# A change to a kernel

A Trainium2 kernel in raw Bass. Each change is traced through the code before it is run; then its result is given, and at the end why.

## The inputs

From the reference program:

~~~python
kernel_name = 'mk_flamingo_gated_d2_seqx_r4_414dc5'
~~~

The reference program's inputs, by name, type and shape:

~~~text
x: float32 [8, 112, 256]
ctx_768: float32 [8, 375, 192]
g_xattn: float32 [2]
g_ffn: float32 [2]
L0_xattn_Wq: float32 [256, 256]
L0_xattn_bq: float32 [256]
L0_xattn_Wk: float32 [192, 256]
L0_xattn_bk: float32 [256]
L0_xattn_Wv: float32 [192, 256]
L0_xattn_bv: float32 [256]
L0_xattn_Wo: float32 [256, 256]
L0_xattn_bo: float32 [256]
L0_ffn_ln_gamma: float32 [256]
L0_ffn_ln_beta: float32 [256]
L0_ffn_abel_w: float32 [256, 256]
L0_ffn_abel_b: float32 [256]
L0_ffn_moe_gate_w: float32 [256, 8]
L0_ffn_moe_gate_b: float32 [8]
L0_ffn_ew1: float32 [8, 256, 512]
L0_ffn_eb1: float32 [8, 512]
L0_ffn_ew2: float32 [8, 512, 256]
L0_ffn_eb2: float32 [8, 256]
L0_ffn_gens: float32 [3, 256, 256]
L0_ffn_gc_w: float32 [512, 1]
L0_ffn_gc_b: float32 [1]
L1_xattn_Wq: float32 [256, 1024]
L1_xattn_Wk: float32 [192, 1024]
L1_xattn_Wv: float32 [192, 1024]
L1_xattn_Wo: float32 [1024, 256]
L1_xattn_bo: float32 [256]
L1_xattn_q_down: float32 [256, 32]
L1_xattn_q_up: float32 [32, 1024]
L1_xattn_q_alpha: float32 [1]
L1_xattn_k_down: float32 [192, 32]
L1_xattn_k_up: float32 [32, 1024]
L1_xattn_k_alpha: float32 [1]
L1_xattn_v_down: float32 [192, 32]
L1_xattn_v_up: float32 [32, 1024]
L1_xattn_v_alpha: float32 [1]
L1_xattn_o_down: float32 [1024, 32]
L1_xattn_o_up: float32 [32, 256]
L1_xattn_o_alpha: float32 [1]
L1_xattn_Wk_ipa: float32 [192, 1024]
L1_xattn_Wv_ipa: float32 [192, 1024]
L1_ffn_Wg_s: float32 [512, 256]
L1_ffn_Wu_s: float32 [512, 256]
L1_ffn_Wd_s: float32 [256, 512]
L1_ffn_Wg: float32 [8, 512, 256]
L1_ffn_Wu: float32 [8, 512, 256]
L1_ffn_Wd: float32 [8, 256, 512]
L1_ffn_Wr: float32 [8, 256]
L1_ffn_rb: float32 [8]
~~~

## The kernel

This version passes the check below. Parts that the changes do not touch are left out, as marked.

~~~python
from contextlib import ExitStack
import concourse.bass as bass
from concourse import mybir
F32 = mybir.dt.float32
F16 = mybir.dt.float16
U32 = mybir.dt.uint32
ALU = mybir.AluOpType
ACT = mybir.ActivationFunctionType
AX = mybir.AxisListType
B, S, C = 8, 112, 256
KV, CKV = 375, 192
H = 16
# ... lines 13 to 15 left out
T = B * S
HT = T // 2
E = 8
FF = 512
NM = FF // 128
WS = 64.0
CLAMP = 10000.0
EPS = 1e-5
IPA = 4
ORG = KV - IPA
RANK = 32
HS = 16.0
OS = 16.0
NP = H // 2
SQ, DEG = 2, 8
# ... lines 31 to 39 left out
STAGE_N = 3072
# ... lines 41 to 45 left out
SLOTS = 128
NT = (2 * T - E) // SLOTS + E
STEPS = B + NT
PIECE = 512
PIECES = 6
PIECES0 = 4
CUTS0 = E * PIECES0
# ... lines 53 to 58 stand in the diff
        self.width = H * dim
        self.tiles = self.width // 128
# ... lines 61 to 97 left out
def build(nc, a, out):
    ctx = ExitStack()
    with ctx:
        def sb(name, shape, dt=F32):
            return ctx.enter_context(nc.sbuf_tensor(name, shape, dt))
        def sem(name):
            return ctx.enter_context(nc.semaphore(name))
        X = sb("X", [S, B, C])
        Y = sb("Y", [S, B, C])
# ... lines 107 to 110 left out
        ST = sb("ST", [128, 2, STAGE_N])
        W0 = sb("W0", [128, 2, PA0_N], F16)
# ... lines 113 to 128 left out
        qflat = qz[:, :, :, :, :].rearrange("p a q h n -> p (a q h n)")
# ... lines 130 to 135 left out
        sums = sb("sums", [S, 2, H])
        rinv = sb("rinv", [S, H])
        tg = sb("tg", [S, 4])
        tgs = sb("tgs", [S, 4])
# ... lines 140 to 145 left out
        m8 = sb("m8", [S, B, 8])
        i8 = sb("i8", [S, B, 8], U32)
        i8f = sb("i8f", [S, B, 8])
        w12 = sb("w12", [S, 4, B])
# ... lines 150 to 159 left out
        SP2 = ctx.enter_context(nc.psum_tensor("sp", [128, 2, 512], F32))
# ... lines 161 to 163 left out
        SB_, TB_, OBK, GB = pb[0:2], pb[2:4], pb[4:6], pb[6:8]
        w1_dram = nc.dram_tensor("w1_scratch", [128, 2, 8 * 1024], F16).ap()
# ... lines 166 to 172 stand in the diff
        VF = V[:, :, :, :, :].rearrange("p a b c d -> p (a b c d)")
        AB = VF[0:S, 7168:7168 + 2 * B * C].bitcast(F32).rearrange("p (b c) -> p b c", b=B)
        junk = qflat[0:S, 7168 - 4 * C:7168].bitcast(F32).rearrange("p (b c) -> p b c", b=2)
        def factors(home):
# ... lines 177 to 180 left out
        ZF = ZA[:, :, :].rearrange("p b c -> p (b c)")
        cut_in = ZF[:, 0:2 * PIECE].rearrange("p (a n) -> p a n", a=2)
        cut_out = ZF[:, 2 * PIECE:4 * PIECE].bitcast(F16).rearrange("p (a q n) -> p a q n", a=2, q=2)
        zeros = W1[:, 0, 0:2 * C].bitcast(F32)
        W1F = W1[:, :, :].rearrange("p q n -> p (q n)")
        cF = cT[:, :, :, :].rearrange("p q k n -> p (q k n)")
        BLK = E * PIECE
# ... lines 188 to 190 left out
        for home, q, c, n in EARLY + LATE:
# ... lines 192 to 195 left out
        for home, q, c, n in HOMES0:
# ... lines 197 to 203 left out
        ys = ST1[:, 2304:2304 + 2 * C].rearrange("p (a n) -> p a n", a=2)
        high0, high1 = ST[:, 0, 1536:3072], ST[:, 1, 1536:3072]
        hf0 = high0[:, 0:2 * FF].rearrange("p (a n) -> p a n", a=2)
        ys0 = high0[:, 2 * FF:2 * FF + 2 * C].rearrange("p (a n) -> p a n", a=2)
# ... lines 208 to 211 left out
        old0 = [W0[:, q, 0:1024] for q in range(2)]
        merge_at = [ZF[:, 0:1024], WKV0[:, :, :].rearrange("p a n -> p (a n)").bitcast(F32)]
        spare = ZF[:, 1024:2048].bitcast(F16)
        merge_cut = [[spare[:, 0:1024], spare[:, 1024:2048]], old0]
# ... lines 216 to 222 stand in the diff
        below16 = rs(0, S // 2).bitcast(F16)
        all16 = rs(56, S // 2).bitcast(F16)
# ... lines 225 to 229 left out
        used, base, upto = rs(340, E), rs(348, E), rs(356, E)
# ... lines 231 to 234 left out
        slot, slot_u = rs(708, 16), rs(724, 16).bitcast(U32)
        share = rs(740, 2 * B).rearrange("p (j b) -> p j b", j=2)
# ... lines 237 to 242 stand in the diff
            return W0[:, q, o + k * n:o + (k + 1) * n]
        def row(name, q):
            o, n = ROW[name]
            return RW[0:1, q, o:o + n]
        def bc(ap, shape):
            return ap.broadcast_to(shape)
        names = """x_in small_in ident_set ones_col const_set ones_set below_set eyes_set
# ... lines 250 to 261 stand in the diff
                s_mm1 mx_done1 exp_done1 t_mm1 hi_done1 lo_done1 pv_mm1 g_mm1 g_hi1 g_free1 r_done1 o_rd1
                ipa_patch1 ipa_sc1 ipa_z1 ipa_m1 ipa_e1 ipa_s1 ipa_r1 ipa_pn1 vi_in0 vi_in1
                rt_mm_0 rt_lg_0 rt_m8_0 rt_i8_0 rt_sm_0 rt_act_0 f_mm_0 f_act_0 f_dve_0
                rt_mm_1 rt_lg_1 rt_m8_1 rt_i8_1 rt_sm_1""".split():
# ... lines 266 to 283 left out
        for k in range(2):
            for g in range(2):
                c0, c1 = g * 4 * KV, (g + 1) * 4 * KV
# ... lines 287 to 291 left out
        LORA_CHUNKS = len(lora_parts)
        chunks1 = []
        for j, (c0, w, dst) in enumerate(lora_parts):
            rows = slice(2 * RANK, 3 * RANK) if j < 2 else slice(RANK, 2 * RANK)
            chunks1.append((3 * RANK, w, a["lora"][:, c0:c0 + w], dst, [(rows, 0, w, dst[rows, :])], []))
        def context_cut(dst, j):
            hi = dst[:, 0, j * 2048:(j + 1) * 2048]
            return hi, [(slice(0, 128), 0, 1024, dst[:, 1, j * 2048:j * 2048 + 1024]),
                        (slice(K2, 128), 1024, 1024, hi[K2:128, 1024:2048])]
        for j, name in enumerate(("ki", "vi")):
            chunks1.append((128, 2048, a["w1" + name], *context_cut(WI1, j), []))
        chunks = chunks0 + chunks1
# ... lines 304 to 310 stand in the diff
            for n in range(first, last):
                if F0 + 2 <= n < F0 + LORA_CHUNKS:
                    sp.wait_ge(s["chunk_lo"], n - 1)
                elif n >= STAGES:
# ... lines 315 to 318 left out
        NAMES = "qkvo"
        def factor_pairs(p):
            name, c0 = NAMES[p // 4], p % 4 * 512
# ... lines 322 to 356 left out
        def merge_lo(dve, h):
            dve.wait_ge(s["merge_hi"], h + 1)
            hi, lo = merge_cut[h % 2]
            rows = slice(0, 128)
            if h in (3, 5):
                rows, lo = slice(K2, 128), hi
# ... lines 363 to 386 left out
        def cut_hi(act, n):
            rows, cols, src, hi, lo, lora = chunks[n]
            chunk_arrived(act, n)
            act.activation(hi, staged(n, 0, cols), ACT.Copy,
                           scale=WS if n not in plain else 1.0).then_inc(s["chunk_hi"], 1)
# ... lines 392 to 394 left out
        def cut_lo(dve, n, j):
            part, c0, w, dst = lo_pieces(n)[j]
            if j == 0:
                dve.wait_ge(s["chunk_hi"], n + 1)
            x = dve.scalar_tensor_tensor(dst, staged(n, c0, w)[part], WS if n not in plain else 1.0,
                                         chunks[n][3][part, c0:c0 + w], ALU.mult, ALU.subtract)
            if j == len(lo_pieces(n)) - 1:
                x.then_inc(s["chunk_lo"], 1)
# ... lines 403 to 443 left out
        def turn_tensor(pe, r, src, ready):
            for n, (k, g) in enumerate(GROUPS):
                i = 4 * r + n
                if k == 0:
                    pe.wait_ge(*ready[g])
                if i >= 2:
                    pe.wait_ge(s["ln_tlo"], i - 1)
                for j in range(4):
                    mm = pe.transpose(turn_bank(r, i)[:, j * S:(j + 1) * S], src[:, 4 * g + j, k * 128:(k + 1) * 128],
                                      identf[0:S, 0:S])
                mm.then_inc(s["ln_tmm"], 1)
# ... lines 455 to 474 left out
        def counts(L):
            F, U = len(L.front), len(L.front) + len(L.out)
# ... lines 477 to 508 left out
        def front_done(L, bv, bs, which):
            F, U, _, _ = counts(L)
# ... lines 511 to 906 left out
                pool.tensor_scalar(whole, whole, WS, None, ALU.mult).then_inc(s["cut_up"], 1)
# ... lines 908 to 911 left out
                pool.tensor_copy(hi, whole).then_inc(s["cut_hi"], 1)
            else:
                pool.wait_ge(s["cut_hi"], n + 1)
                pool.tensor_tensor(lo, whole, hi, ALU.subtract).then_inc(s["cut_lo"], 1)
# ... lines 916 to 1040 left out
        def router_tensor(pe, l, turned):
            name, bias = ("gate", "gate_b") if l == 0 else ("router1", "rb")
            pe.wait_ge(s["ln_tlo"], turned)
            for b in range(B):
                dst = pb[4][0:S, b * E:(b + 1) * E]
# ... lines 1046 to 1053 left out
        def router_scalar(act, l):
# ... lines 1055 to 1057 left out
            else:
                act.wait_ge(s["rt_mm_1"], 1)
                act.activation(lg[:, :, :], pb[4][0:S, 0:B * E].rearrange("p (b e) -> p b e", b=B), ACT.Sigmoid,
                               scale=1.0 / WS).then_inc(s["rt_lg_1"], 1)
# ... lines 1062 to 1080 left out
        GATE, UP, XB, HB2, YB = pb[0:2], pb[2:4], pb[4], pb[5], pb[6:8]
        def rows(t):
# ... lines 1083 to 1087 left out
        def ranks_gpsimd(pool):
            pool.memset(all16, 1.0).then_inc(s["rank_set"], 1)
            pool.memset(oh16[:, 16, :], 0.0).then_inc(s["rank_set"], 1)
            pool.iota(full, [[SLOTS, 7]], base=0, channel_multiplier=0, allow_small_or_imprecise_dtypes=True)\
                .then_inc(s["rank_set"], 1)
            pool.iota(number, [[1, NT]], base=0, channel_multiplier=0, allow_small_or_imprecise_dtypes=True)\
                .then_inc(s["rank_set"], 1)
            pool.iota(expert, [[0, 1]], base=0, channel_multiplier=1, allow_small_or_imprecise_dtypes=True)\
# ... lines 1096 to 1101 stand in the diff
        def earlier_vector(dve):
            dve.wait_ge(s["ident_set"], 6)
            dve.tensor_tensor(earlier, bc(iota8[:, :].unsqueeze(2), [S, E, E]), bc(iota8[:, :].unsqueeze(1), [S, E, E]),
                              ALU.is_gt).then_inc(s["rank_cleared"], 1)
# ... lines 1106 to 1112 stand in the diff
            else:
                dve.tensor_scalar(tgs[:, 3:4], tg[:, 3:4], 1.0 / (WS * HS), None, ALU.mult)\
                   .then_inc(s["rank_cleared"], 1)
# ... lines 1116 to 1127 left out
            if l == 0:
                dve.tensor_tensor(w12[:, 2, :], m8[:, :, 0], m8[:, :, 1], ALU.subtract).then_inc(sm, 1)
                dve.wait_ge(s["rt_act_0"], 1)
                dve.tensor_scalar(w12[:, 1, :], w12[:, 0, :], -1.0, 1.0, ALU.mult, ALU.add).then_inc(sm, 1)
# ... lines 1132 to 1138 stand in the diff
            dve.tensor_tensor(several[:, :, 0:7], bc(counts_.unsqueeze(2), [S, E, 7]),
                              bc(full.unsqueeze(1), [S, E, 7]), ALU.is_gt).then_inc(done, 1)
            dve.wait_ge(done, d0 + 1)
            dve.tensor_reduce(used, several[:, :, 0:7], AX.X, ALU.add).then_inc(done, 1)
# ... lines 1143 to 1157 left out
            dve.tensor_copy(slot_u, slot).then_inc(s["slot_set"], 1)
# ... lines 1159 to 1165 left out
            dve.tensor_scalar(owner_i, owner, float(E - 1), None, ALU.min).then_inc(s["owner_set"], 1)
            if l == 0:
                dve.tensor_scalar(owner, owner, float(E - 1), None, ALU.min).then_inc(s["sel_set"], 1)
                dve.wait_ge(s["sel_set"], 1)
                dve.scalar_tensor_tensor(sel[:, :, :], bc(owner[0:E * NM, :].unsqueeze(1), [E * NM, NM, NT]), float(NM),
                                         bc(unit[:, :].unsqueeze(2), [E * NM, NM, NT]), ALU.mult, ALU.add)\
                   .then_inc(s["sel_set"], 1)
                dve.wait_ge(s["sel_set"], 2)
                dve.tensor_scalar(sel[:, :, :], sel[:, :, :], expert, None, ALU.is_equal).then_inc(s["sel_set"], 1)
                dve.tensor_scalar(sel16, owner[0:E, :], expert[0:E], HS, ALU.is_equal, ALU.mult)\
# ... lines 1176 to 1188 stand in the diff
            pe.wait_ge(s["bias_set"], 1)
            pe.wait_ge(s["sel_set"], 4)
            pe.matmul(pb[1][:, 0:NM * NT], b1T[:, :], sel[:, :, :].rearrange("p m i -> p (m i)"), start=True, stop=True)\
              .then_inc(s["bias_mm"], 1)
        def bias_vector(dve):
            dve.wait_ge(s["bias_mm"], 1)
            dve.tensor_copy(b1T[:, :], pb[0][0:E * NM, 0:128]).then_inc(s["bias_set"], 1)
            dve.wait_ge(s["bias_mm"], 2)
            dve.tensor_copy(tile_bias, pb[1][:, 0:NM * NT]).then_inc(s["bias_set"], 1)
        def tiles0_tensor(pe):
# ... lines 1199 to 1206 stand in the diff
                mm.then_inc(s["x_mm"], 1)
            def up(i):
# ... lines 1209 to 1225 left out
            def down(i):
# ... lines 1227 to 1229 left out
                dst = YB[i % 2][:, 0:C]
# ... lines 1231 to 1261 left out
        def cut_x0_vector(dve, i):
            dve.wait_ge(s["x_hi"], i + 1)
            dve.scalar_tensor_tensor(xsT0[:, i % 3, 1, :, :], XB[:, 0:C].rearrange("p (k n) -> p k n", k=2), 1.0,
                                     xsT0[:, i % 3, 0, :, :], ALU.mult, ALU.subtract).then_inc(s["x_lo"], 1)
# ... lines 1266 to 1282 stand in the diff
                    act.wait_ge(s["up_mm0"], i + 1)
                    if i >= 2:
                        act.wait_ge(s["h_lo"], i - 1)
                    for m in range(NM):
                        x = act.activation(hf0[:, i % 2, m * SLOTS:(m + 1) * SLOTS],
# ... lines 1288 to 1297 stand in the diff
        def tiles0_vector(dve):
            for i in range(2):
                cut_x0_vector(dve, i)
            for i in range(NT + 1):
                if i + 2 < NT:
                    cut_x0_vector(dve, i + 2)
                if i < NT:
# ... lines 1305 to 1308 left out
                    dve.tensor_scalar(hi, hf0[:, i % 2, :], HS, None, ALU.mult).then_inc(s["h_hi"], 1)
                    dve.wait_ge(s["h_hi"], i + 1)
                    dve.scalar_tensor_tensor(hTs0[:, i % 2, 1, :, :].rearrange("p k n -> p (k n)"), hf0[:, i % 2, :],
                                             HS, hi, ALU.mult, ALU.subtract).then_inc(s["h_lo"], 1)
                expm_vector(dve, units_beside(i))
                for p in PRODUCTS[i]:
# ... lines 1315 to 1357 stand in the diff
                    rows_in(3)
                if i + 4 < NT:
# ... lines 1360 to 1364 left out
        def tiles_tensor(pe):
# ... lines 1366 to 1391 left out
            def turn_h(t):
# ... lines 1393 to 1395 left out
                for m in range(NM):
                    mm = pe.transpose(HB2[:, m * SLOTS:m * SLOTS + rows(t)], hfs[0:rows(t), t % 2, m * 128:(m + 1) * 128],
                                      identf[0:rows(t), 0:rows(t)])
                mm.then_inc(s["h_mm"], 1)
# ... lines 1400 to 1407 stand in the diff
            def down(t):
                pe.wait_ge(s["h_lo"], NT + t + 1)
                if t >= 2:
                    pe.wait_ge(s["y_rd"], NT + t - 1)
                i = 0
                for k in range(NM):
                    for qa, qb in PARTS:
                        mm = pe.matmul(YB[t % 2][0:rows(t), 0:C], hTs[:, t % 2, qa, k, 0:rows(t)],
# ... lines 1416 to 1418 left out
            for t in range(STEPS + 2):
                if t < STEPS:
                    up(t)
                if t == 0:
# ... lines 1423 to 1428 stand in the diff
                    down(t - 2)
                for u in rows_ahead(t)[1:]:
                    turn_x(u)
        def tiles_scalar(act):
# ... lines 1433 to 1439 left out
            def cut_x(t):
                i = t - B
                act.wait_ge(s["x_mm"], NT + i + 1)
                if i >= 2:
                    act.wait_ge(s["up_mm2"], t - 1)
                act.activation(xsT[:, t % 2, 0, :, :], XB[:, 0:C].rearrange("p (k n) -> p k n", k=2), ACT.Copy)\
                   .then_inc(s["x_hi"], 1)
# ... lines 1447 to 1460 stand in the diff
                        act.wait_ge(s["h_f"], t - 1)
                    act.activation(sgs[0:rows(t), t % 2, :], GATE[t % 2][0:rows(t), :], ACT.Silu, scale=1.0 / WS)\
                       .then_inc(s["gate_act"], 1)
                if 1 <= t <= STEPS:
# ... lines 1465 to 1474 stand in the diff
                    dve.wait_ge(s["gate_act"], t + 1)
                    dve.wait_ge(s["up_mm2"], t + 1)
# ... lines 1477 to 1487 left out
                for u in rows_ahead(t):
                    dve.wait_ge(s["x_hi"], NT + u - B + 1)
                    dve.scalar_tensor_tensor(xsT[:, u % 2, 1, :, :], XB[:, 0:C].rearrange("p (k n) -> p k n", k=2), 1.0,
                                             xsT[:, u % 2, 0, :, :], ALU.mult, ALU.subtract).then_inc(s["x_lo"], 1)
                if 2 <= t < B + 2:
                    u = t - 2
# ... lines 1494 to 1524 stand in the diff
                    dst = home[:, 0:n * BLK].rearrange("p (c m) -> p c m", c=n)[:, :, e * PIECE:(e + 1) * PIECE]
                    sp.dma_start(dst, cut_dram[e + 1, :, q, c:c + n, :]).then_inc(s["routed_in"][1], 16)
        def tiles_sync(sp):
            sp.dma_start(SW, cut_dram[0, :, :, :, :]).then_inc(s["shared_in"][0], 16)
            weights_sync(sp, LATE)
            sp.wait_ge(s["scattered"], 16 * 4 * B)
            for i in range(NT):
# ... lines 1532 to 1540 stand in the diff
        for _ in range(SQ):
            EU += [("turn", g, 0) for g in range(3)] + [("square", g, 0) for g in range(3)]
        EU += [("turn", 0, 0), ("turn", 1, 0), ("pair", 1, 0), ("pair", 0, 0)]
        KEPT = [n for n, (kind, g, t) in enumerate(EU) if kind == "square" or (kind == "horner" and t == 1)]
        HORNER = 3 * (DEG - 1)
# ... lines 1546 to 1550 left out
        def expm_tensor(pe, units):
            for n in units:
                kind, g, t = EU[n]
                bank = exp_bank(n)
                if n == 0:
                    pe.wait_ge(s["e_lo"], 4)
                    pe.wait_ge(s["eyes_set"], 1)
                if kind == "pair":
                    pe.wait_ge(s["e_lo"], 4 + n)
                elif HORNER <= n < HORNER + 3:
                    pe.wait_ge(s["e_lo"], 4 + HORNER)
                elif n >= 2:
                    pe.wait_ge(s["e_lo"], 4 + n - (1 if n < HORNER else 2))
                if kind == "turn":
                    last = [i for i, k in enumerate(KEPT) if k < n and EU[k][1] == g][-1]
                    pe.wait_ge(s["e_f"], 6 + last + 1)
                    for c in range(2):
                        for m in range(2):
                            mm = pe.transpose(bank[:, c * 256 + m * 128:c * 256 + (m + 1) * 128],
                                              RF[:, g, m, c * 128:(c + 1) * 128], identf[:, :])
                else:
                    left = BT if kind == "horner" else RT
                    right = 2 if kind == "pair" else g
                    for m in range(2):
                        i = 0
                        for k in range(2):
                            if kind == "horner" and k == 1:
                                c0 = m * 256 + m * 128
                                pe.matmul(bank[:, c0:c0 + 128], eyes[:, 0, :], eyes[:, t - 1, :],
                                          start=False, stop=False)
                            for qa, qb in PARTS:
                                mm = pe.matmul(bank[:, m * 256:(m + 1) * 256], left[:, qa, g, k, m * 128:(m + 1) * 128],
                                               R16[:, qb, right, k, :], start=(i == 0), stop=(i == 5))
                                i += 1
                mm.then_inc(s["e_mm"], 1)
        GT = VF[:, 7168:7168 + 3072].bitcast(F32).rearrange("p (g n) -> p g n", g=3)
        def expm_first_scalar(act):
            act.wait_ge(s["e_in"], 32)
            act.activation(BT[:, 0, :, :, :].rearrange("p g k n -> p g (k n)"), GT, ACT.Copy,
                           scale=WS / 2 ** SQ).then_inc(s["e_hi"], 1)
# ... lines 1591 to 1625 left out
        def expm_vector(dve, units):
            for n in units:
# ... lines 1628 to 1635 left out
                dve.scalar_tensor_tensor(part[:, 1, :, :], src, unit_scale(n), part[:, 0, :, :], ALU.mult,
                                         ALU.subtract).then_inc(s["e_lo"], 1)
                if n == 22:
# ... lines 1639 to 1647 stand in the diff
            for b in range(B):
# ... lines 1649 to 1657 left out
        def gate_abel_vector(dve):
            dve.tensor_tensor(gam[:, 2, :], gam[:, 2, :], gam[:, 3, :], ALU.add).then_inc(s["mix"], 1)
            dve.wait_ge(s["mix"], 1)
            dve.wait_ge(s["f_act_0"], B)
            for b in range(B):
                if b >= 2:
                    dve.wait_ge(s["mix"], 1 + b - 2 + 1)
                dve.tensor_tensor_reduce(junk[:, b % 2, :], AB[:, b, :], gam[:, 2, :], 1.0, 0.0, ALU.mult,
                                         ALU.add, zz[:, 0, b:b + 1]).then_inc(s["mix"], 1)
        def residual_abel_vector(dve):
            dve.tensor_tensor(Y[:, :, :], Y[:, :, :], AB[:, :, :], ALU.add).then_inc(s["mix"], 1)
            dve.wait_ge(s["mix"], B + 2)
            dve.scalar_tensor_tensor(X[:, :, :].rearrange("p b c -> p (b c)"), Y[:, :, :].rearrange("p b c -> p (b c)"),
                                     tg[:, 1:2], X[:, :, :].rearrange("p b c -> p (b c)"), ALU.mult, ALU.add)\
               .then_inc(s["mix"], 1)
            dve.wait_ge(s["mix"], B + 3)
# ... lines 1674 to 1677 left out
        def mix_vector(dve):
            done = B + 3
# ... lines 1680 to 1694 left out
            dve.tensor_tensor(zz[:, 0, :], zz[:, 0, :], zz[:, 2, :], ALU.add).then_inc(s["mix"], 1)
            dve.wait_ge(s["f_act_0"], B + 1)
            dve.tensor_scalar(zz[:, 2, :], zz[:, 1, :], tg[:, 1:2], None, ALU.mult).then_inc(s["mix"], 1)
# ... lines 1698 to 1707 left out
        FFN0 = 2 + B
# ... lines 1709 to 1711 left out
        def _(sp):
# ... lines 1713 to 1718 left out
            chunks_sync(sp, 0, NC0)
# ... lines 1720 to 1727 stand in the diff
            pieces_stored(sp, CUTS0)
            for e in range(E):
                for home, q, c, n in HOMES0:
                    dst = home[:, 0:n * BLK].rearrange("p (c m) -> p c m", c=n)[:, :, e * PIECE:(e + 1) * PIECE]
# ... lines 1732 to 1739 stand in the diff
            for q, part in enumerate((vi_sb, vi_sb2)):
# ... lines 1741 to 1745 left out
            sp.wait_ge(s["g_free1"], G_ALL[1] - 2 * len(layers[1].out))
# ... lines 1747 to 1753 stand in the diff
            pool.wait_ge(s["below_set"], 1)
            pool.memset(zeros, 0.0).then_inc(s["zero_set"], 1)
# ... lines 1756 to 1782 left out
        def _(act):
# ... lines 1784 to 1794 left out
            act.wait_ge(s["e_lo"], 1)
# ... lines 1796 to 1803 stand in the diff
            ipa_scalar(act)
# ... lines 1805 to 1814 left out
        def _(dve):
# ... lines 1816 to 1833 left out
            affine(dve, 0, SPLIT_AT, s["ffn"])
            turn_vector(dve, 1)
            earlier_vector(dve)
# ... lines 1837 to 1851 stand in the diff
            expm_vector(dve, range(HORNER, len(EU)))
            turn_vector(dve, 2)
            cut_lo(dve, F0 + LORA_CHUNKS + 1, 1)
# ... lines 1855 to 1862 left out
            norm_vector(dve, 4, X, Y)
# ... lines 1864 to 1870 stand in the diff
            turn_tensor(pe, 0, Y, halves_of(0))
            pe.wait_ge(s["ln_tlo"], 4)
            pe.wait_ge(s["chunk_lo"], NC0)
# ... lines 1874 to 1877 left out
            turn_tensor(pe, 1, Z, [(s["ffn"], 2), (s["ffn_rest"], 2)])
# ... lines 1879 to 1889 stand in the diff
            ipa_tensor(pe)
            turn_tensor(pe, 3, Y, halves_of(3))
# ... lines 1892 to 1960 left out
~~~

## The check

Each version is built for the chip and then run in the instruction-level simulator with its race detector on. The run must end, and the outputs must be finite and agree with the reference within bounds. A version can fail by a data race, a semaphore race, a deadlock, NaN or inf, wrong values, a read of memory that it has not written, or a refusal by the build. The simulator fills memory that was never written with NaN and refuses most reads of bytes that still belong to an earlier tile.

## Change 1, to the kernel above

~~~diff
--- before.py
+++ after.py
@@ -53,6 +53,8 @@
 CUTS = CUTS0 + (E + 1) * PIECES
 FIRST_LAYER = 48
 HEAD = 12
+JUNK = T
+WLOW = 2048.0
 class Layer:
     def __init__(self, index, dim):
         self.index, self.dim = index, dim
@@ -166,7 +168,7 @@
         cut0_dram = nc.dram_tensor("cut_scratch0", [E, 128, 2, PIECES0, PIECE], F16).ap()
         cut_dram = nc.dram_tensor("cut_scratch", [E + 1, 128, 2, PIECES, PIECE], F16).ap()
         xs_dram = nc.dram_tensor("slots_in", [NT * SLOTS, C], F32).ap()
-        ys_dram = nc.dram_tensor("slots_out", [NT * SLOTS, C], F32).ap()
+        sum_dram = [nc.dram_tensor(f"sums{l}", [T + SLOTS, C], F32).ap() for l in range(2)]
         vi_dram = nc.dram_tensor("vi_scratch", [B * IPA, 2, 1024], F16).ap()
         kT = [[KT[:, (2 * p + q) * 3000:(2 * p + q + 1) * 3000].rearrange("p (t k) -> p t k", t=8)
                for q in range(2)] for p in range(2)]
@@ -216,7 +218,6 @@
         back0 = VF[0:S, 0:2 * B * C].bitcast(F32).rearrange("p (b n) -> p b n", b=B)
         sgs = ZF[:, 0:2 * FF].rearrange("p (a n) -> p a n", a=2)
         hfs = ZF[:, 2 * FF:4 * FF].rearrange("p (a n) -> p a n", a=2)
-        back = qflat[0:S, 0:2 * B * C].bitcast(F32).rearrange("p (b n) -> p b n", b=B)
         RS = wdTA[:, :, :].rearrange("p a n -> p (a n)").bitcast(F32)
         def rs(at, n):
             return RS[0:S, at:at + n]
@@ -237,6 +238,16 @@
         sel16, expert = rs(784, 12).bitcast(F16)[0:E, 0:NT], rs(797, 1)[0:E * NM]
         tile_bias = RS[:, 800:800 + NM * NT]
         unit = sb("unit", [E * NM, NM])
+        bounds = sb("bounds", [S, NT + 1])
+        lane = sb("lane", [S, SLOTS], F16)
+        token = sb("token", [S, 16], F16)
+        spare_row = sb("spare_row", [128, 1])
+        tile_no, weight_rest = sb("tile_no", [S, 16]), sb("weight_rest", [S, 16])
+        place, weight_hi, weight_lo = (sb(n, [S, 16], F16) for n in ("place", "weight_hi", "weight_lo"))
+        slot_weight = sb("slot_weight", [128, NT])
+        slot_empty = sb("slot_empty", [128, NT])
+        slot_row = sb("slot_row", [128, NT], U32)
+        table_homes = [(high1.bitcast(F16), W0[:, 0, :]), (qflat, qflat[:, 2736:3744])]
         sel = sb("sel", [E * NM, NM, NT])
         def w0(name, q, k):
             o, n = PA0[name]
@@ -250,12 +261,13 @@
             tanh_done lora_scale
             merge_mm merge_added merge_hi merge_lo w1_in chunk_hi chunk_lo
             ln_stats ln_aggr ln_small ln_sqrt ln_norm ln_tmm ln_thi ln_tlo
-            cut_up cut_hi cut_lo zero_set zero_out rank_set rank_cleared oh_set rank_mm rank owner_set slot_set
-            scattered sel_set bias_mm bias_set up_mm0 h_act0 moe_row gate_mm gate_act up_mm2 h_f h_mm h_hi h_lo y_mm y_rd x_mm x_hi x_lo
+            cut_up cut_hi cut_lo zero_set zero_out rank_set rank_cleared oh_set rank_mm rank owner_set slot_set table table_mm table_set
+            added0 added1 sum_set
+            scattered sel_set bias_mm bias_set up_mm0 h_act0 gate_mm gate_act up_mm2 h_f h_mm h_hi h_lo y_mm y_rd x_mm x_hi x_lo
             ipa_mm ipa_hi ipa_lo ipa_stored ipa_ctx ffn ffn_rest mix halves1""".split()
         s = {n: sem(n) for n in names}
         for n, count in (("piece_in", 2), ("piece_out", 2), ("merge_in", 2), ("merge_out", 2), ("shared_in", 1), ("routed_in", 2), ("xs_in", 3),
-                         ("ys_out", 2), ("back_in", B)):
+                         ("sum_in", 2)):
             s[n] = [sem(f"{n}{i}") for i in range(count)]
         s["chunk_in"] = [sem(f"chunk_in{i}") for i in range(STAGES)]
         for n in """s_mm0 qz_done0 mx_done0 clip_done0 exp_done0 t_mm0 hi_done0 pv_mm0 g_mm0 g_hi0 g_free0 r_done0 o_rd0
@@ -304,7 +316,8 @@
         F0 = len(chunks0)
         def staged(n, c0, w):
             if F0 <= n < F0 + LORA_CHUNKS:
-                return ST[0:chunks[n][0], (n - F0) % 2, 1536 + c0:1536 + c0 + w]
+                home = merge_at[1] if (n - F0) % 2 else high0
+                return home[0:chunks[n][0], c0:c0 + w]
             o = (n % STAGES) * CHUNK_N + c0
             return flat[0:chunks[n][0], o:o + w]
         def chunks_sync(sp, first, last):
@@ -1096,6 +1109,14 @@
                 .then_inc(s["rank_set"], 1)
             pool.iota(unit[:, :], [[1, NM]], base=0, channel_multiplier=0, allow_small_or_imprecise_dtypes=True)\
                 .then_inc(s["rank_set"], 1)
+            pool.iota(bounds[:, :], [[SLOTS, NT + 1]], base=0, channel_multiplier=0,
+                      allow_small_or_imprecise_dtypes=True).then_inc(s["rank_set"], 1)
+            pool.iota(lane[:, :], [[1, SLOTS]], base=0, channel_multiplier=0, allow_small_or_imprecise_dtypes=True)\
+                .then_inc(s["rank_set"], 1)
+            pool.iota(token[:, :], [[0, 2], [S, B]], base=1, channel_multiplier=1, allow_small_or_imprecise_dtypes=True)\
+                .then_inc(s["rank_set"], 1)
+            pool.iota(spare_row[:, :], [[0, 1]], base=JUNK + 1, channel_multiplier=1,
+                      allow_small_or_imprecise_dtypes=True).then_inc(s["rank_set"], 1)
             pool.wait_ge(s["rank_set"], 1)
             pool.affine_select(out=below16, in_=all16, compare_op=ALU.is_gt, fill=0.0, base=0, pattern=[[1, S]],
                                channel_multiplier=-1).then_inc(s["rank_set"], 1)
@@ -1106,7 +1127,7 @@
         def route_vector(dve, l):
             sm = s[f"rt_sm_{l}"]
             if l == 0:
-                dve.wait_ge(s["rank_set"], 7)
+                dve.wait_ge(s["rank_set"], 11)
                 dve.wait_ge(s["rt_mm_0"], 1)
                 dve.tensor_scalar(lg[:, :, :], pb[4][0:S, 0:B * E].rearrange("p (b e) -> p b e", b=B), 1.0 / WS,
                                   None, ALU.mult).then_inc(s["rt_lg_0"], 1)
@@ -1132,7 +1153,7 @@
             else:
                 dve.wait_ge(s["rank_cleared"], 2)
                 for j in range(2):
-                    dve.tensor_scalar(share[:, j, :], m8[:, :, j], tgs[:, 3:4], None, ALU.mult).then_inc(sm, 1)
+                    dve.tensor_scalar(share[:, j, :], m8[:, :, j], tg[:, 3:4], None, ALU.mult).then_inc(sm, 1)
             done, d0 = s["rank"], 10 * l
             counts_ = XB[0:S, 16 * E:17 * E]
             dve.wait_ge(s["rank_mm"], l + 1)
@@ -1176,13 +1197,82 @@
                    .then_inc(s["sel_set"], 1)
         def ranks_tensor(pe, l):
             flat16 = oh16.rearrange("p n e -> p (n e)")
-            pe.wait_ge(s["rank_set"], 7)
+            pe.wait_ge(s["rank_set"], 11)
             pe.wait_ge(s["oh_set"], 2 * l + 2)
             pe.matmul(XB[0:S, 0:17 * E], below16, flat16[:, 0:17 * E], start=True, stop=False)
             for d in range(1, 17):
                 w = min(16, 17 - d) * E
                 mm = pe.matmul(XB[0:S, d * E:d * E + w], all16, flat16[:, 0:w], start=False, stop=(d == 16))
             mm.then_inc(s["rank_mm"], 1)
+        TABLE = 12
+        def table_parts(l):
+            home, values = table_homes[l]
+            chosen = home[0:S, 0:16 * SLOTS].rearrange("p (n m) -> p n m", n=16)
+            at_least = home[0:S, 2048:2048 + 16 * (NT + 1)].rearrange("p (n i) -> p n i", n=16)
+            in_tile = home[0:S, 2400:2400 + 16 * NT].rearrange("p (n i) -> p n i", n=16)
+            return chosen, at_least, in_tile, values[0:S, 0:3 * 16 * NT].rearrange("p (v n i) -> p v n i", v=3, n=16)
+        def table_vector(dve, l, first, last):
+            tab, d = s["table"], TABLE * l
+            chosen, at_least, in_tile, values = table_parts(l)
+            weights = (w12[:, 0:2, :] if l == 0 else share).rearrange("p j b -> p (j b)")
+            def of(x):
+                return bc(x.unsqueeze(2), [S, 16, NT])
+            for step in range(first, last):
+                if step == 0:
+                    dve.wait_ge(s["rank_set"], 11)
+                    dve.wait_ge(s[f"rt_sm_{l}"], 3)
+                    dve.wait_ge(s["slot_set"], l + 1)
+                    x = dve.tensor_tensor(at_least, bc(slot.unsqueeze(2), [S, 16, NT + 1]),
+                                          bc(bounds[:, :].unsqueeze(1), [S, 16, NT + 1]), ALU.is_ge)
+                elif step == 1:
+                    dve.wait_ge(tab, d + 1)
+                    x = dve.tensor_tensor(in_tile, at_least[:, :, 0:NT], at_least[:, :, 1:NT + 1], ALU.subtract)
+                elif step == 2:
+                    x = dve.tensor_reduce(tile_no[:, :], at_least[:, :, 1:NT + 1], AX.X, ALU.add)
+                elif step == 3:
+                    x = dve.tensor_copy(weight_hi[:, :], weights)
+                elif step == 4:
+                    dve.wait_ge(tab, d + 4)
+                    x = dve.tensor_tensor(weight_rest[:, :], weights, weight_hi[:, :], ALU.subtract)
+                elif step == 5:
+                    dve.wait_ge(tab, d + 5)
+                    x = dve.tensor_scalar(weight_lo[:, :], weight_rest[:, :], WLOW, None, ALU.mult)
+                elif step == 6:
+                    x = dve.scalar_tensor_tensor(place[:, :], tile_no[:, :], -float(SLOTS), slot, ALU.mult, ALU.add)
+                elif step in (7, 8, 9):
+                    dve.wait_ge(tab, d + 6)
+                    x = dve.tensor_tensor(values[:, step - 7, :, :], in_tile,
+                                          of((token, weight_hi, weight_lo)[step - 7][:, :]), ALU.mult)
+                else:
+                    dve.wait_ge(tab, d + 7)
+                    n = slice(8 * (step - 10), 8 * (step - 9))
+                    x = dve.tensor_tensor(chosen[:, n, :], bc(lane[:, :].unsqueeze(1), [S, 8, SLOTS]),
+                                          bc(place[:, n].unsqueeze(2), [S, 8, SLOTS]), ALU.is_equal)
+                x.then_inc(tab, 1)
+        TAB = XB[:, 448:448 + 3 * NT]
+        def table_tensor(pe, l):
+            pe.wait_ge(s["table"], TABLE * (l + 1))
+            chosen, _, _, values = table_parts(l)
+            for n in range(16):
+                mm = pe.matmul(TAB, chosen[:, n, :], values[:, :, n, :], start=(n == 0), stop=(n == 15))
+            mm.then_inc(s["table_mm"], 1)
+        def table_end_vector(dve, l):
+            done, d = s["table_set"], 4 * l
+            dve.wait_ge(s["table_mm"], l + 1)
+            dve.tensor_scalar(slot_weight[:, :], TAB[:, 2 * NT:3 * NT], 1.0 / WLOW, None, ALU.mult).then_inc(done, 1)
+            dve.tensor_scalar(slot_empty[:, :], TAB[:, 0:NT], 1.0, spare_row[:, 0:1], ALU.is_lt, ALU.mult)\
+               .then_inc(done, 1)
+            dve.wait_ge(done, d + 2)
+            dve.scalar_tensor_tensor(slot_row[:, :], TAB[:, 0:NT], -1.0, slot_empty[:, :], ALU.add, ALU.add)\
+               .then_inc(done, 1)
+            dve.tensor_tensor(slot_weight[:, :], TAB[:, NT:2 * NT], slot_weight[:, :], ALU.add).then_inc(done, 1)
+        def add_gpsimd(pool, l, i, source):
+            if i == 0:
+                pool.wait_ge(s["table_set"], 4 * (l + 1))
+            else:
+                pool.wait_ge(s[f"added{l}"], 16 * i)
+            pool.indirect_dma_start(sum_dram[l][:, :], bass.IndirectOffsetOnAxis(ap=slot_row[:, i:i + 1], axis=0),
+                                    source, None, compute_op=ALU.add).then_inc(s[f"added{l}"], 16)
         def bias_tensor(pe):
             pe.transpose(pb[0][0:E * NM, 0:128], b1[:, :, :].rearrange("p e m -> p (e m)"), identf[:, :])\
               .then_inc(s["bias_mm"], 1)
@@ -1199,8 +1289,7 @@
             owner_of = {}
             def turn_x(i):
                 pe.wait_ge(s["xs_in"][i % 3], 16 * (i // 3 + 1))
-                if i >= 1:
-                    pe.wait_ge(s["x_lo"], i)
+                pe.wait_ge(*((s["x_lo"], i) if i else (s["table_set"], 4)))
                 for k in range(2):
                     mm = pe.transpose(XB[:, k * SLOTS:(k + 1) * SLOTS], xs0[:, i % 3, k * 128:(k + 1) * 128],
                                       identf[:, :])
@@ -1266,17 +1355,17 @@
         def tiles0_scalar(act):
             def give(i):
                 act.wait_ge(s["y_mm"], i + 1)
+                if i == 0:
+                    act.wait_ge(s["table_set"], 4)
                 if i >= 2:
-                    act.wait_ge(s["ys_out"][i % 2], 16 * (i // 2))
-                act.activation(ys0[:, i % 2, :], YB[i % 2][:, 0:C], ACT.Copy, scale=1.0 / (WS * HS))\
+                    act.wait_ge(s["added0"], 16 * (i - 1))
+                act.activation(ys0[:, i % 2, :], YB[i % 2][:, 0:C], ACT.Copy, scale=slot_weight[:, i:i + 1])\
                    .then_inc(s["y_rd"], 1)
-            def store(i):
-                act.wait_ge(s["y_rd"], i + 1)
-                act.dma_start(ys_dram[i * SLOTS:(i + 1) * SLOTS, :], ys0[:, i % 2, :]).then_inc(s["ys_out"][i % 2], 16)
             for i in range(2):
                 cut_x0_scalar(act, i)
             act.wait_ge(s["bias_set"], 2)
-            for i in range(NT + 2):
+            act.wait_ge(s["chunk_lo"], F0 + LORA_CHUNKS)
+            for i in range(NT + 1):
                 if i + 2 < NT:
                     cut_x0_scalar(act, i + 2)
                 if i < NT:
@@ -1288,10 +1377,8 @@
                                            pb[i % 2][:, m * SLOTS:(m + 1) * SLOTS], ACT.Gelu,
                                            bias=tile_bias[:, m * NT + i:m * NT + i + 1], scale=1.0 / WS)
                     x.then_inc(s["h_act0"], 1)
-                if 1 <= i < NT + 1:
+                if i >= 1:
                     give(i - 1)
-                if i >= 2:
-                    store(i - 2)
                 expm_scalar(act, units_beside(i))
                 for h in HIGHS[i]:
                     merge_hi(act, h)
@@ -1315,43 +1402,27 @@
                     merge_add(dve, p)
                 for h in LOWS[i]:
                     merge_lo(dve, h)
-        def places0(b):
-            return [(b, Y[:, b, :]), (B + b, back0[:, b, :])]
         def rows0_gpsimd(pool):
-            pool.wait_ge(s["zero_out"], 16)
+            pool.wait_ge(s["zero_out"], 16 * 3)
             pool.wait_ge(s["slot_set"], 1)
             for b in range(B):
-                for n, _ in places0(b):
+                for n in (b, B + b):
                     pool.indirect_dma_start(xs_dram[:, :], bass.IndirectOffsetOnAxis(ap=slot_u[:, n:n + 1], axis=0),
                                             Z[:, b, :], None).then_inc(s["scattered"], 16)
-            pool.wait_ge(s["scattered"], 16 * 2 * B)
-            for parity in range(2):
-                pool.wait_ge(s["ys_out"][parity], 16 * ((NT + 1 - parity) // 2))
-            pool.wait_ge(s["mix"], B + 3)
-            for b in range(B):
-                for n, dst in places0(b):
-                    pool.indirect_dma_start(dst, None, ys_dram[:, :],
-                                            bass.IndirectOffsetOnAxis(ap=slot_u[:, n:n + 1], axis=0))\
-                        .then_inc(s["back_in"][b], 16)
-        def combine0_vector(dve, b):
-            if b == 0:
-                dve.wait_ge(s["rt_sm_0"], 3)
-            dve.wait_ge(s["back_in"][b], 32)
-            (_, first), (_, second) = places0(b)
-            dve.tensor_scalar(first, first, w12[:, 0, b:b + 1], None, ALU.mult).then_inc(s["moe_row"], 1)
-            dve.wait_ge(s["moe_row"], 2 * b + 1)
-            dve.scalar_tensor_tensor(first, second, w12[:, 1, b:b + 1], first, ALU.mult, ALU.add)\
-               .then_inc(s["moe_row"], 1)
+            for i in range(NT):
+                pool.wait_ge(s["y_rd"], i + 1)
+                add_gpsimd(pool, 0, i, ys0[:, i % 2, :])
         def tiles0_sync(sp):
             def rows_in(i):
                 if i >= 3:
                     sp.wait_ge(s["x_mm"], i - 2)
                 sp.dma_start(xs0[:, i % 3, :], xs_dram[i * SLOTS:(i + 1) * SLOTS, :]).then_inc(s["xs_in"][i % 3], 16)
-            sp.wait_ge(s["chunk_lo"], F0 + LORA_CHUNKS)
+            sp.wait_ge(s["table_mm"], 1)
             sp.wait_ge(s["scattered"], 16 * 2 * B)
             for i in range(3):
                 rows_in(i)
             merge_fetch(sp, 0)
+            sp.wait_ge(s["chunk_lo"], F0 + LORA_CHUNKS)
             merge_fetch(sp, 1)
             for i in range(NT + 4):
                 if i == 0:
@@ -1400,8 +1471,7 @@
             def turn_x(t):
                 i = t - B
                 pe.wait_ge(s["xs_in"][i % 3], 16 * (NT // 3 + i // 3 + 1))
-                if i >= 1:
-                    pe.wait_ge(s["x_lo"], NT + i)
+                pe.wait_ge(*((s["x_lo"], NT + i) if i else (s["table_set"], 8)))
                 for k in range(2):
                     mm = pe.transpose(XB[:, k * SLOTS:(k + 1) * SLOTS], xs[:, i % 3, k * 128:(k + 1) * 128], identf[:, :])
                 mm.then_inc(s["x_mm"], 1)
@@ -1423,6 +1493,8 @@
                     ranks_tensor(pe, 1)
                 if 1 <= t <= STEPS:
                     turn_h(t - 1)
+                if t == 6:
+                    table_tensor(pe, 1)
                 for u in rows_ahead(t)[:1]:
                     turn_x(u)
                 if t >= 2:
@@ -1447,14 +1519,13 @@
             def give(t):
                 i = t - B
                 act.wait_ge(s["y_mm"], NT + t + 1)
+                if i == 0:
+                    act.wait_ge(s["table_set"], 8)
                 if i >= 2:
-                    act.wait_ge(s["ys_out"][i % 2], 16 * ((NT + 1 - i % 2) // 2 + i // 2))
-                act.activation(ys[:, i % 2, :], YB[t % 2][:, 0:C], ACT.Copy).then_inc(s["y_rd"], 1)
-            def store(t):
-                i = t - B
-                act.wait_ge(s["y_rd"], NT + t + 1)
-                act.dma_start(ys_dram[i * SLOTS:(i + 1) * SLOTS, :], ys[:, i % 2, :]).then_inc(s["ys_out"][i % 2], 16)
-            for t in range(STEPS + 3):
+                    act.wait_ge(s["added1"], 16 * (i - 1))
+                act.activation(ys[:, i % 2, :], YB[t % 2][:, 0:C], ACT.Copy, scale=slot_weight[:, i:i + 1])\
+                   .then_inc(s["y_rd"], 1)
+            for t in range(STEPS + 2):
                 if t < STEPS:
                     act.wait_ge(s["gate_mm"], t + 1)
                     if t >= 2:
@@ -1465,10 +1536,8 @@
                     cut_h(t - 1)
                 for u in rows_ahead(t):
                     cut_x(u)
-                if B + 2 <= t < STEPS + 2:
+                if t >= B + 2:
                     give(t - 2)
-                if t >= B + 3:
-                    store(t - 3)
         def tiles_vector(dve):
             for t in range(STEPS + 2):
                 if t < STEPS:
@@ -1494,31 +1563,21 @@
                     dve.wait_ge(s["y_mm"], NT + u + 1)
                     dve.scalar_tensor_tensor(X[:, u, :], YB[u % 2][0:S, 0:C], tgs[:, 3:4], X[:, u, :], ALU.mult,
                                              ALU.add).then_inc(s["y_rd"], 1)
-        def places(b):
-            return [(b, Y[:, b, :]), (B + b, back[:, b, :])]
+                if 1 <= t <= 5:
+                    table_vector(dve, 1, *((0, 3), (3, 7), (7, 10), (10, 11), (11, 12))[t - 1])
+                if t == 6:
+                    table_end_vector(dve, 1)
         def rows_gpsimd(pool):
-            pool.wait_ge(s["zero_out"], 16)
+            pool.wait_ge(s["zero_out"], 16 * 3)
             pool.wait_ge(s["slot_set"], 2)
             for b in range(B):
-                for n, _ in places(b):
+                for n in (b, B + b):
                     pool.indirect_dma_start(xs_dram[:, :], bass.IndirectOffsetOnAxis(ap=slot_u[:, n:n + 1], axis=0),
                                             Y[:, b, :], None).then_inc(s["scattered"], 16)
-            pool.wait_ge(s["scattered"], 16 * 4 * B)
-            for parity in range(2):
-                pool.wait_ge(s["ys_out"][parity], 32 * ((NT + 1 - parity) // 2))
-            for b in range(B):
-                for n, dst in places(b):
-                    pool.indirect_dma_start(dst, None, ys_dram[:, :],
-                                            bass.IndirectOffsetOnAxis(ap=slot_u[:, n:n + 1], axis=0))\
-                        .then_inc(s["back_in"][b], 16)
-        def combine_vector(dve):
-            dve.wait_ge(s["rt_sm_1"], 3)
-            for b in range(B):
-                dve.wait_ge(s["back_in"][b], 64)
-                for j, (n, g) in enumerate(places(b)):
-                    dve.scalar_tensor_tensor(X[:, b, :], g, share[:, j, b:b + 1], X[:, b, :], ALU.mult, ALU.add)\
-                       .then_inc(s["ffn"], 1)
-                    dve.wait_ge(s["ffn"], FFN0 + 2 * b + j + 1)
+            pool.wait_ge(s["sum_set"], 16)
+            for i in range(NT):
+                pool.wait_ge(s["y_rd"], NT + B + i + 1)
+                add_gpsimd(pool, 1, i, ys[:, i % 2, :])
         def weights_sync(sp, homes):
             for home, q, c, n in homes:
                 for e in range(E):
@@ -1532,9 +1591,12 @@
                 if i >= 3:
                     sp.wait_ge(s["x_mm"], NT + i - 2)
                 sp.dma_start(xs[:, i % 3, :], xs_dram[i * SLOTS:(i + 1) * SLOTS, :]).then_inc(s["xs_in"][i % 3], 16)
-            for b in range(0, B, 2):
-                sp.wait_ge(s["ffn"], FFN0 + 2 * b + 4)
-                sp.dma_start(out[b:b + 2].rearrange("b s c -> s b c"), X[:, b:b + 2, :]).then_inc(s["x_in"], 16)
+                if i == 4:
+                    sp.wait_ge(s["y_rd"], NT + B)
+                    sp.dma_start(sum_dram[1][0:T, :].rearrange("(b s) c -> s b c", b=B), X[:, :, :])\
+                      .then_inc(s["sum_set"], 16)
+            sp.wait_ge(s["added1"], 16 * NT)
+            sp.dma_start(out.rearrange("b s c -> (b s) c"), sum_dram[1][0:T, :]).then_inc(s["x_in"], 16)
         EU = []
         for t in range(DEG - 1, 0, -1):
             EU += [("horner", g, t) for g in range(3)]
@@ -1639,9 +1701,10 @@
                     own_context(dve)
                 if n in (28, 31, 34):
                     cut_lo(dve, F0 + LORA_CHUNKS + (n - 28) // 6, (n - 28) // 3 % 2)
-                for b in range(B):
-                    if n == len(EU) - 11 + b + b // 2:
-                        combine0_vector(dve, b)
+                if n == HORNER + 1:
+                    gate_abel_vector(dve)
+                if n == HORNER + 4:
+                    residual_abel_vector(dve)
         def mix_tensor(pe, turned):
             pe.wait_ge(s["ln_tlo"], turned)
             pe.wait_ge(s["e_lo"], 4 + len(EU))
@@ -1720,8 +1783,11 @@
             sp.wait_ge(s["zero_set"], 1)
             sp.dma_start(xs_dram.rearrange("(t p) c -> p t c", p=SLOTS), bc(zeros.unsqueeze(1), [128, NT, C]))\
                 .then_inc(s["zero_out"], 16)
+            sp.dma_start(sum_dram[0].rearrange("(t p) c -> p t c", p=SLOTS), bc(zeros.unsqueeze(1), [128, B, C]))\
+                .then_inc(s["zero_out"], 16)
+            sp.dma_start(sum_dram[1][T:T + SLOTS, :], zeros).then_inc(s["zero_out"], 16)
             pieces_sync(sp)
-            sp.wait_ge(s["zero_out"], 16)
+            sp.wait_ge(s["zero_out"], 16 * 3)
             sp.wait_ge(s["g_free0"], G_ALL[0])
             sp.dma_start(GT.rearrange("p g n -> p (g n)"), a["gens"][0, :, :]).then_inc(s["e_in"], 16)
             sp.dma_start(RF.rearrange("p g k n -> p (g k n)"), a["gens"][1, :, :]).then_inc(s["e_in"], 16)
@@ -1732,8 +1798,11 @@
                     sp.dma_start(dst, cut0_dram[e, :, q, c:c + n, :]).then_inc(s["routed_in"][0], 16)
             chunks_sync(sp, F0, F0 + LORA_CHUNKS)
             tiles0_sync(sp)
-            for parity in range(2):
-                sp.wait_ge(s["ys_out"][parity], 16 * ((NT + 1 - parity) // 2))
+            sp.wait_ge(s["added0"], 16 * NT)
+            for g in range(2):
+                rows = slice(g * HT, (g + 1) * HT)
+                sp.dma_start(back0[:, 4 * g:4 * g + 4, :], sum_dram[0][rows, :].rearrange("(b s) c -> s b c", s=S))\
+                  .then_inc(s["sum_in"][g], 16)
             chunks_sync(sp, F0 + LORA_CHUNKS, NC1)
             merged_sync(sp)
             sp.wait_ge(s["ipa_lo"], 3)
@@ -1747,7 +1816,7 @@
             weights_sync(sp, EARLY)
             sp.wait_ge(s["g_free1"], G_ALL[1])
             tiles_sync(sp)
-            sp.wait_ge(s["x_in"], 16 * 5)
+            sp.wait_ge(s["x_in"], 16 * 2)
         @block.gpsimd
         def _(pool):
             pool.memset(cT[K2:128, 1, 1, :], 1.0).then_inc(s["below_set"], 1)
@@ -1796,8 +1865,8 @@
             abel_scalar(act)
             for n in range(HEAD):
                 expm_scalar(act, [n])
-                if n % 2 and n // 2 < LORA_CHUNKS:
-                    cut_hi(act, F0 + n // 2)
+                if n < LORA_CHUNKS:
+                    cut_hi(act, F0 + n)
             tiles0_scalar(act)
             expm_scalar(act, range(HORNER, len(EU)))
             turn_scalar(act, 2)
@@ -1837,15 +1906,14 @@
             expm_first_vector(dve)
             eyes_vector(dve)
             route_vector(dve, 0)
+            table_vector(dve, 0, 0, TABLE)
             bias_vector(dve)
             for n in range(HEAD):
                 expm_vector(dve, [n])
-                if n == 2:
-                    gate_abel_vector(dve)
-                if n == 4:
-                    residual_abel_vector(dve)
-                if n >= 2 and n % 2 == 0 and n // 2 <= LORA_CHUNKS:
-                    cut_lo(dve, F0 + n // 2 - 1, 0)
+                if 1 <= n <= LORA_CHUNKS:
+                    cut_lo(dve, F0 + n - 1, 0)
+                if n == 6:
+                    table_end_vector(dve, 0)
             tiles0_vector(dve)
             for h in [h for i in range(NT + 1, NT + 4) for h in LOWS[i]]:
                 merge_lo(dve, h)
@@ -1864,7 +1932,6 @@
             turn_vector(dve, 4)
             route_vector(dve, 1)
             tiles_vector(dve)
-            combine_vector(dve)
         @block.tensor
         def _(pe):
             pe.wait_ge(s["ident_set"], 2)
@@ -1879,11 +1946,13 @@
             router_tensor(pe, 0, 8)
             abel_tensor(pe)
             bias_tensor(pe)
-            expm_tensor(pe, range(HEAD))
+            expm_tensor(pe, range(4))
+            table_tensor(pe, 0)
+            expm_tensor(pe, range(4, HEAD))
             tiles0_tensor(pe)
             pe.wait_ge(s["y_rd"], NT)
             expm_tensor(pe, range(HORNER, len(EU)))
-            turn_tensor(pe, 2, Y, [(s["moe_row"], B), (s["moe_row"], 2 * B)])
+            turn_tensor(pe, 2, back0, [(s["sum_in"][g], 16) for g in range(2)])
             mix_tensor(pe, 12)
             pe.wait_ge(s["chunk_lo"], NC1)
             pe.wait_ge(s["ipa_ctx"], 4)
~~~

### Trace

1. Inventory in diff order.
- Constants: JUNK = 896, WLOW = 2048. `ys_dram` becomes two `sum_dram` tensors of [1024, 256].
- `back` goes. Twelve small SBUF tensors appear, with `table_homes` in high1/W0 and in qflat.
- Semaphores `table`, `table_mm`, `table_set`, `added0/1`, `sum_set`, `sum_in` come in. `moe_row`, `ys_out`, `back_in` go.
- LoRA staging moves from high0/high1 to high0/`merge_at[1]`.
- Four more iotas; `rank_set` waits go from 7 to 11. `share` uses `tg` instead of `tgs`.
- New: `table_vector`, `table_tensor` (XB 448:511), `table_end_vector`, `add_gpsimd`.
- `give` in both layers scales by `slot_weight`, and the stores go. Gathers and combines go; scatter-adds come in. Output is a DRAM to DRAM copy.
- The abel steps move to units 22 and 25. Zero fills triple. Turn 2 reads `back0`. `x_in` is expected at 32.

2. Sizes. T = 896 and NT = 1784 // 128 + 8 = 21. `TAB = XB[:, 448:448 + 3 * NT]` ends at column 511 of 512, so one bank holds it. `chosen` takes 0:2048 and `at_least` 2048:2400 (16*22 = 352). `in_tile` takes 2400:2736, and `values` is 1008 wide, exactly `qflat[:, 2736:3744]`. high1 as F16 is 3072 wide. These fit.

3. Table arithmetic. Can a slot miss its tile? For slot 300, `at_least` is 1 for bounds 0, 128 and 256. `in_tile` is then 1 only at tile 2, `tile_no` is 2 and `place` is 300 - 256 = 44. Token b=7, s=111 gives 1 + 784 + 111 = 896, exact in fp16. `chosen` is 1.0 only at lane 44. The product leaves token+1, weight_hi and weight_lo at partition 44, column 2.

4. Empty slots. The token sum is 0, so `is_lt` 1.0 gives 1 times `spare_row` = 897 + p, and the row is 0 - 1 + 897 + p = 896 + p. That ends at 1023 for p = 127, inside 1024 rows. Indices within one scatter must be unique: spare rows differ by p, and the two experts of a token lie in different tiles. No index repeats.

5. Do accumulating DMAs overlap? `pool.wait_ge(s[f"added{l}"], 16 * i)` stands before scatter i, so each waits for the full count of all earlier ones. Layer 0 is zeroed first (`zero_out` 48, three full DMAs). Layer 1 rows 0:896 come from X under `sum_set` 16, and its tail from `zero_out`. Accumulate is issued from GpSimd, as the DMA rule asks.

6. Buffer reuse of ys0. For i = 2, `give` waits `added0` >= 16, which is scatter 0 finished. For i = 20 it waits 304, which is scatter 18, on the same parity. ys of layer 1 has the same form.

7. DVE waits inside the table. Step 1 waits d+1. Step 2 reads `at_least`, already covered. Step 4 waits d+4, step 5 d+5, steps 7 to 9 d+6, which covers tile_no, hi, rest and lo; steps 10 and 11 wait d+7 for `place`. In `table_end_vector`, `done, d + 2` covers both first results before the two that read them. Nothing is open here.

8. PSUM bank of XB in layer 0. PE `table_tensor(pe, 0)` comes after `expm_tensor(range(4))`. DVE reads TAB at n == 6, and `turn_x(0)` waits `table_set` 4 before writing XB. PE units 4, 5, 6 follow the table matmul, so DVE can reach n == 6. `exp_bank` is left out, yet units run beside tiles that use XB.

9. Layer 1 ordering. PE runs `table_tensor(pe, 1)` at t = 6, after DVE table steps at t = 1..5. If `rows_ahead(6)` held u = 8, DVE would wait for `x_hi` before its `table_end_vector`, while `turn_x(8)` waits for `table_set` 8: a cycle. If it starts at t = 7 there is none. The definition is left out; taking `[:1]` and `[1:]` separately fits a two-row trip. This remains a small open risk.

10. SP at i == 4. The row load for i = 4 is issued first, then `y_rd` NT + 8 is awaited. PE reaches `down(7)` at t = 9, needing few routed rows, so no cycle shows. The count mixes DVE and Act increments: `down(8)` needs only NT + 7, so Act's give(8) could supply the eighth. It comes a whole PE step later than `down(7)`. The same mixture already feeds `down(9)`. It is a possible hazard, not a certain one.

11. Scale of the layer 0 result. The removed line had `scale=1.0 / (WS * HS)`. YB therefore holds WS*HS = 64*16 = 1024 times the expert output; h is cut with `HS`, `sel16` carries HS, and the parts of `down` shown are unchanged. Where does the 1/1024 go now? The new line is `scale=slot_weight[:, i:i + 1]`.

12. Following `slot_weight`: `weights` is `w12[:, 0:2, :]`, raw, with `w12[1] = 1 - w12[0]`. `weight_hi` is a plain copy. `weight_lo` is the rest times WLOW, and `table_end_vector` multiplies the low part by `1.0 / WLOW`. Then it adds `TAB[:, NT:2 * NT]` unscaled. With weight 0.7 the scale is 0.7, not 0.7/1024. No other factor enters: `in_tile` and `chosen` are 0 or 1.

13. Could the later path divide? `sum_dram[0]` is copied straight into `back0`, and turn 2 reads `back0` where it formerly read the correctly scaled Y. The shown changes touch no scale in the turn or the mix. So the layer 0 MoE result enters 1024 times too large.

14. Layer 1 check. Formerly `ys` was an unscaled copy and `share = m8 * tgs[3]`, with `tgs[:, 3:4] = tg[:, 3:4] / (WS * HS)` computed in the shown line. Now `share = m8 * tg[3]`, and `give` applies it to raw YB. The shared-expert line beside it still uses `tgs[:, 3:4]` on the same YB banks, confirming that YB carries 1024. The routed sum is thus added to X at 1024 times its value and copied directly to `out`.

15. Could this become inf rather than finite error? Layer 1's route to `out` is all fp32 after YB, so that error is finite. Layer 0's enlarged value passes an fp16 cut in turn 2 (limit 65504). Overflow would need expert outputs of tens, or extra scaling in unseen lines. It is possible, less likely.

16. Remaining places. Moving the abel reads to units 22 and 25 keeps Y live across the tiles; the homes that could alias it are left out. Table 1 writes qflat during the tiles; its weight homes are also left out. `x_in` now totals 16 + 16, matching 32. `sum_in` has one full DMA per half. W0's last reader before table 0 is in unseen lines.

17. Forecast. The lost 1/(WS*HS) is certain on every schedule and reaches the output directly in layer 1. The open aliasing, `rows_ahead` and overflow questions are only possible. The run should end with finite values far outside the bounds.

Verdict before the run: it gives wrong values (chance of passing: 7 in 100).

### Result

The version failed with a semaphore race.

~~~text
SemaphoreRace: Activation (I-3296) increments semaphore 157:y_rd from 29 to 30 and is not ordered after SP (I-649)'s wait for it >= 29, which can be met by DVE (I-5533) (incremented it to 29) and also by this update: on hardware the wait may pass after either.
~~~

## Trying a fix

Step 10 named it: SP's `y_rd` wait for 29 = NT + B counts DVE's eighth shared row, and Activation's `give(8)` can supply it instead. Ordering `give(8)` after DVE's 29 also covers the later counts. Steps 11 to 14's missing 1/(WS*HS) is mended in `table_end_vector`.

~~~diff
--- before.py
+++ after.py
@@ -1260,5 +1260,6 @@
             done, d = s["table_set"], 4 * l
             dve.wait_ge(s["table_mm"], l + 1)
-            dve.tensor_scalar(slot_weight[:, :], TAB[:, 2 * NT:3 * NT], 1.0 / WLOW, None, ALU.mult).then_inc(done, 1)
+            dve.tensor_scalar(slot_weight[:, :], TAB[:, 2 * NT:3 * NT], 1.0 / (WLOW * WS * HS), None, ALU.mult)\
+               .then_inc(done, 1)
             dve.tensor_scalar(slot_empty[:, :], TAB[:, 0:NT], 1.0, spare_row[:, 0:1], ALU.is_lt, ALU.mult)\
                .then_inc(done, 1)
@@ -1266,5 +1267,6 @@
             dve.scalar_tensor_tensor(slot_row[:, :], TAB[:, 0:NT], -1.0, slot_empty[:, :], ALU.add, ALU.add)\
                .then_inc(done, 1)
-            dve.tensor_tensor(slot_weight[:, :], TAB[:, NT:2 * NT], slot_weight[:, :], ALU.add).then_inc(done, 1)
+            dve.scalar_tensor_tensor(slot_weight[:, :], TAB[:, NT:2 * NT], 1.0 / (WS * HS), slot_weight[:, :], ALU.mult,
+                                     ALU.add).then_inc(done, 1)
         def add_gpsimd(pool, l, i, source):
             if i == 0:
@@ -1522,4 +1524,5 @@
                 if i == 0:
                     act.wait_ge(s["table_set"], 8)
+                    act.wait_ge(s["y_rd"], NT + B)
                 if i >= 2:
                     act.wait_ge(s["added1"], 16 * (i - 1))
~~~

Activation's first routed increment now follows DVE's 29, so it cannot stand in for the row SP awaits. DVE's eighth row needs `down(7)`, which precedes `down(8)` on PE, so no cycle appears. Both weight parts carry 1/1024, an exact power of two, with one PSUM input per instruction. The remaining risk is a later race that this message hid, or aliasing and scales in left-out lines. Chance of passing: 77 in 100.

The patched version passed the check.

The run confirms that the build, the races and the values hold with all hunks together; no run tested the wait without the scale hunks, and the patched version was not run on a chip. The wait cures the race with more order than the data needs: `give(8)` reads another bank than u = 7, and gives up its freedom to run beside that update. A semaphore for Act's copies alone would keep it.

## Why change 1 failed

The rule comes from the message and the settled reading of a wait for at least a count: an increment that the wait did not count is safe when ordered after the wait, or after the increments that it counted. Act's `give(8)` had neither order. The printed waits ask only for u = 6, through the 28 in `down(8)`.

Before the change the printed lines of SP had no wait on `y_rd` in layer 1. It stored X after waits on `ffn`, which DVE alone raised in `combine_vector`, behind its own eight updates in program order.

On a chip the engines run independently, as the Trainium skill's architecture overview says, so the failing version is likely exposed to a copy of X that misses the last update of `X[:, 7, :]` (not run). The left-out cut lines could narrow that window.

For the second fault the rule is arithmetic: a factor removed from one scale has to return somewhere on the same path to the result; here the patch puts it in the scale that replaces the old one, on both parts of the split weight.

The trace in hindsight. Step 10 held the fault and let it go, leaning on "It comes a whole PE step later than `down(7)`". PE issue distance says nothing about when DVE finishes u = 7. Step 17 then left the point out of the forecast and expected the run to end with finite wrong values, although the check rejects an ambiguous wait whether or not the wrong increment wins. Step 5 relied on `sum_set` for layer 1 without asking what orders the copy of X behind its last update.

Two engines incrementing `y_rd` also stand in the first passing kernel, where PE waits for 29 at `down(9)`. That wait is not by itself proof of safety for SP's. The printed lines do not fully show what ordered PE's.

The second fault, steps 11 to 14, is real by the code: 1/(WS * HS) was lost in both layers. The patched version restores it on both parts of `slot_weight` and passes the value check. The race stopped the failing version first, so the effect of the missing factor on the outputs was never seen.

To carry over. When a change adds a wait on a semaphore that two engines increment, check from the waits and each engine's program order whether the other engine's next increment is ordered after that wait or after the increments it is meant to count; if it is ordered after neither and can meet the wait in place of an increment that the wait is meant to count, treat it as a failure of this check rather than a timing possibility.
